# A change to a kernel

A Trainium2 kernel in raw Bass. Each change is traced through the code before it is run; then its result is given, and at the end why.

## The inputs

From the reference program:

~~~python
kernel_name = 'mk_flamingo_gated_d2_seqx_r8_d053f9'
~~~

The reference program's inputs, by name, type and shape:

~~~text
x: float32 [2, 512, 128]
ctx_1024: float32 [2, 77, 128]
g_xattn: float32 [2]
g_ffn: float32 [2]
L0_xattn_Wq: float32 [128, 512]
L0_xattn_Wkv: float32 [128, 1024]
L0_xattn_Wout: float32 [512, 128]
L0_xattn_gm: float32 [128]
L0_xattn_bm: float32 [128]
L0_xattn_gl: float32 [128]
L0_xattn_bl: float32 [128]
L0_ffn_w1: float32 [512, 128]
L0_ffn_conv_w: float32 [512, 1, 3]
L0_ffn_conv_b: float32 [512]
L0_ffn_w2: float32 [128, 512]
L1_xattn_Wq: float32 [128, 128]
L1_xattn_bq: float32 [128]
L1_xattn_Wk: float32 [128, 128]
L1_xattn_bk: float32 [128]
L1_xattn_Wv: float32 [128, 128]
L1_xattn_bv: float32 [128]
L1_xattn_Wo: float32 [128, 128]
L1_xattn_bo: float32 [128]
L1_ffn_gate_w: float32 [8, 128]
L1_ffn_wg: float32 [8, 64, 128]
L1_ffn_wu: float32 [8, 64, 128]
L1_ffn_wd: float32 [8, 128, 64]
L1_ffn_sg: float32 [64, 128]
L1_ffn_su: float32 [64, 128]
L1_ffn_sd: float32 [128, 64]
~~~

## The kernel

This version passes the check below. Parts that the changes do not touch are left out, as marked.

~~~python
from contextlib import ExitStack
import numpy as np
import concourse.bass as bass
from concourse import mybir
F32 = mybir.dt.float32
F32R = mybir.dt.float32r
BF16 = mybir.dt.bfloat16
U32 = mybir.dt.uint32
ALU = mybir.AluOpType
ACT = mybir.ActivationFunctionType
AX = mybir.AxisListType
P = 128
D = 128
B = 2
S = 512
C = 77
QT = S // P
NT = B * QT
H0, DH0 = 8, 64
IN0 = H0 * DH0
KEYS0 = S + C
KP = 5 * P
KEVEN = KEYS0 + 1
KA = 296
K0 = 512 - KA
HID = 512
HC = HID // P
H1, DH1 = 16, 8
HH = H1 // 2
E1, F1 = 8, 64
MH = E1 * F1
MT = MH + F1
EPS = 1e-5
MAGIC = float(1.5 * 2 ** 23)
SLOTS = 3
COLS = ["gl", "bl", "gm", "bm", "bq", "bqs", "bk", "bks", "bv", "gx0", "gx1", "gf0", "gf1"]
CONV_W = len(COLS)
CONV_B = CONV_W + 3 * HC
NCOL = CONV_B + HC + 1
K_ID, K_ONE, K_IOTA, K_MASK = 0, P, 2 * P, 2 * P + E1
K_CQ = K_MASK + H1
K_SQ = K_CQ + S
K_CK = K_SQ + S
K_SK = K_CK + C
NCONST = K_SK + C
def steps():
    def attention(b):
        out = []
        for h in range(H0):
            units = [("u", b, h, qt) for qt in range(QT)]
            out += units[:2]
            if h + 1 < H0:
                out += [("q", b, (h + 1) // 2)] * (h % 2) + [("k", b, h + 1)]
            if (b, h) == (0, 2):
                out += [("s", b)]
            out += units[2:3] + ([("o", b, h - 1)] if h else []) + units[3:]
        return out
    def begin(b):
        return [("x0", b), ("q", b, 0), ("k", b, 0)]
    def values(b):
        return [("v", b, j) for j in range(3)]
    def rest(b):
        out = [("o", b, H0 - 1), ("-",), ("f1", b)] + [("f2", b, c) for c in range(HC)]
        out += [("f3", b, t) for t in range(QT)] + [("f4", b, t) for t in range(QT)]
        out += [("a3", b), ("a1", b), ("a2", b)]
        out += [("a4", b, t, h) for t in range(QT) for h in range(2)] + [("-",), ("-",)]
        out += [("a6", b), ("-",), ("m1", b), ("m3", b)]
        out += [("m2", b, t) for t in range(QT)] + [("m4", b, t) for t in range(QT)]
        return out
    def spread(few, many):
        out, done = [], 0
        for n, item in enumerate(many):
            out.append(item)
            until = (n + 1) * len(few) // len(many)
            out += few[done:until]
            done = until
        return out
    few = [item for item in rest(0) if item != ("-",)]
    one, two = attention(0), attention(1)
    return (begin(0) + values(0) + one[:-3] + begin(1) + one[-3:] + two[:2] + values(1)
            + spread(few, two[2:]) + [("-",)] * 4 + rest(1))
STEPS = steps()
AT = {item: n for n, item in enumerate(STEPS) if item != ("-",)}
REAL = [item for item in STEPS if item != ("-",)]
NTH = {item: n for n, item in enumerate(REAL)}
EAGER = ("q", "k", "v", "u", "o", "a4")
def upto(item):
    return sum(x[0] == item[0] for x in REAL[:NTH[item] + 1])
def mega_kernel(nc, x, ctx, ctxT, cols, wq, wk, wv, wout, w1T, w2T, l1w, bo, wgu, wdT, const, out):
    stack = ExitStack()
    with stack:
        def sb(name, shape, dt=F32):
            return stack.enter_context(nc.sbuf_tensor(name, shape, dt))
        def sem(name):
            return stack.enter_context(nc.semaphore(name))
        slots = [stack.enter_context(nc.psum_tensor(f"slot{i}", [P, 2 * 512], F32)) for i in range(SLOTS)]
        accs = [stack.enter_context(nc.psum_tensor(f"acc{i}", [P, 512], F32)) for i in range(2)]
        X = sb("X", [P, NT, D])
        CT = sb("CT", [C, B, D])
        CTT = sb("CTT", [P, B, C])
        COL = sb("COL", [P, NCOL])
        WQ = sb("WQ", [P, IN0])
        WK = sb("WK", [P, H0, P])
        WV = sb("WV", [P, IN0])
        WOUT = sb("WOUT", [P, H0, D])
        W1 = sb("W1", [P, HID])
        W2 = sb("W2", [P, HC, D])
        L1W = sb("L1W", [P, 6, D])
        BO = sb("BO", [1, D])
        WGU = sb("WGU", [P, 2 * MT + E1])
        WD = sb("WD", [P, 5, D])
        K = sb("K", [P, NCONST])
        ident, ones = K[:, K_ID:K_ID + P], K[:, K_ONE:K_ONE + P]
        identb = sb("identb", [P, P], BF16)
        bnx = sb("bnx", [P, 4, NT, 6])
        mvx = sb("mvx", [P, 4, NT, 2])
        vex = sb("vex", [P, 4, NT])
        bnc = sb("bnc", [C, B, 6])
        mvc = sb("mvc", [C, B, 2])
        vec = sb("vec", [C, B])
        mhalf = sb("mhalf", [P, NT])
        tg = sb("tg", [P, 4])
        ws = sb("ws", [P, 2, 4])
        cw = sb("cw", [P, 3 * HC])
        g2 = sb("g2", [P, 1])
        aq = sb("aq", [P, NT, 4])
        aq2 = sb("aq2", [P, NT, 4])
        nm0 = sb("nm0", [P, SLOTS])
        sum0 = sb("sum0", [P, B, H0, QT])
        rec0 = sb("rec0", [P, B, H0, QT])
        mx1 = sb("mx1", [P, 4, HH])
        rec1 = sb("rec1", [P, NT, H1])
# ... lines 133 to 139 left out
        XN = sb("XN", [P, NT, D])
        CN = sb("CN", [C, B, D])
        LT = sb("LT", [P, B, KEVEN])
        XQT = X2T = X3T = LT[:, :, 0:S]
        Q = sb("Q", [P, 2, 2, S], F32R)
        KH = sb("KH", [P, 2, KEVEN], F32R)
        KL = sb("KL", [P, 2, KEVEN], F32R)
        V = sb("V", [P, 5, H0, 2, DH0], F32R)
        PR = sb("PR", [P, SLOTS, KP])
        PH = sb("PH", [P, 2, 5, 2 * P], F32R)
        PL = sb("PL", [P, 2, 5, 2 * P], F32R)
        OT = sb("OT", [P, 2, S])
        X1 = sb("X1", [P, NT, D])
        X2 = X
        W1Q = sb("W1Q", [P, HID])
        W2Q = sb("W2Q", [P, HC * D], BF16)
        YC = sb("YC", [P, HC, S])
        TH = sb("TH", [P, 2, S])
        QM = sb("QM", [P, 2, HID])
        QB = sb("QB", [P, 4, HID], BF16)
        QBT = sb("QBT", [P, 2, HID], BF16)
        RC = sb("RC", [P, 2, S])
        Q1 = sb("Q1", [P, S])
        K1 = sb("K1", [P, B, C])
        KBD = sb("KBD", [P, H1, C])
# ... lines 165 to 170 left out
        HB = TH
        SHT = sb("SHT", [P, QT, F1])
        HM = sb("HM", [P, QT, MT])
        HT = sb("HT", [P, 2, KP])
        Y = X
# ... lines 176 to 218 left out
        rounded = sem("rounded")
        qb_ready = sem("qb_ready")
        qbt_ready = sem("qbt_ready")
        f_done = sem("f_done")
        x2_ready = sem("x2_ready")
        x2t_ready = sem("x2t_ready")
        q1_ready = sem("q1_ready")
        kv1_ready = sem("kv1_ready")
        shifted = sem("shifted")
        exp1_ready = sem("exp1_ready")
        p1_turned = sem("p1_turned")
        pt1_ready = sem("pt1_ready")
        pv1_done = sem("pv1_done")
        a1_ready = sem("a1_ready")
        a1t_ready = sem("a1t_ready")
        ya_done = sem("ya_done")
        x3_ready = sem("x3_ready")
        x3t_ready = sem("x3t_ready")
        logits_copied = sem("logits_copied")
        logits_ready = sem("logits_ready")
        exps_ready = sem("exps_ready")
        shared_tanh = sem("shared_tanh")
        shared_ready = sem("shared_ready")
        weights_ready = sem("weights_ready")
        gate_tanh = sem("gate_tanh")
        hid_ready = sem("hid_ready")
        hidw_ready = sem("hidw_ready")
        ht_ready = sem("ht_ready")
        ym_done = sem("ym_done")
        y_ready = sem("y_ready")
        block = stack.enter_context(nc.Block())
        heads_out = [item for item in REAL if item[0] == "o"]
        def value_chunks(j):
            return [(0, 2 * j, P), (1, 2 * j + 1, P)] if j < 2 else [(0, 4, C)]
        def last_read(item):
            n = upto(item)
            return {"u": (pt_ready, n), "x0": (lt_ready, 2 * n), "v": (v_ready, 2 * n - n // 3), "q": (q_ready, 2 * n), "k": (k_ready, n),
                    "s": (wmean_ready, n), "o": (o_added, QT * n), "f1": (xqt_ready, n), "f2": (conv_done, n),
                    "f3": (rounded, n), "f4": (x2_ready, n), "a3": (kv1_ready, n), "a1": (x2t_ready, n),
                    "a2": (q1_ready, n), "a4": (a1_ready, n), "a6": (x3_ready, n), "m1": (x3t_ready, n),
                    "m3": (shared_ready, n), "m2": (hid_ready, n), "m4": (y_ready, n)}[item[0]]
        def slot(item):
            return slots[NTH[item] % SLOTS]
        def col(name):
            return COL[:, COLS.index(name):COLS.index(name) + 1]
        def walk(stages, late, ahead=None):
            for i in range(len(STEPS) + 4):
                due = [(n, f, STEPS[i - k]) for n, f in enumerate(stages) for k in range(min(i + 1, 5))
                       if i - k < len(STEPS) and STEPS[i - k] != ("-",)
                       and k == (late[n] if STEPS[i - k][0] == "u" else n)]
                if i < len(STEPS) and STEPS[i][0] not in EAGER:
                    due.sort(key=lambda d: (0, d[0]) if d[2][0] == "u" else (1, -d[0]))
                due.sort(key=lambda d: d[2][0] != "u" or d[0] != ahead)
                for n, f, item in due:
                    f(item)
        @block.sync
        def _(sp):
            xv = x.rearrange("(t p) d -> p t d", p=P)
            for b in range(B):
                sp.dma_start(X[:, b * QT:(b + 1) * QT, :], xv[:, b * QT:(b + 1) * QT, :]).then_inc(ld[f"x{b}"], 16)
            sp.dma_start(WV[:], wv).then_inc(ld["wv"], 16)
            sp.dma_start(WK[:], wk.rearrange("p (h c) -> p h c", h=H0)).then_inc(ld["wk"], 16)
            sp.dma_start(W2[:], w2T.rearrange("(c p) d -> p c d", p=P)).then_inc(ld["ffn"], 16)
            sp.dma_start(W1[:], w1T).then_inc(ld["ffn"], 16)
            sp.dma_start(WOUT[:], wout.rearrange("(h p) d -> p h d", p=P)).then_inc(ld["wout"], 16)
            sp.dma_start(L1W[:], l1w.rearrange("p (k d) -> p k d", d=D)).then_inc(ld["l1"], 16)
            sp.dma_start(BO[:], bo).then_inc(ld["l1"], 16)
            sp.dma_start(CTT[:], ctxT.rearrange("p (b c) -> p b c", b=B)).then_inc(ld["l1"], 16)
            sp.dma_start(WGU[:], wgu).then_inc(ld["moe"], 16)
            sp.dma_start(WD[:], wdT.rearrange("(c p) d -> p c d", p=P)).then_inc(ld["moe"], 16)
            ov = out.rearrange("(t p) d -> t p d", p=P)
            for t in range(NT):
                sp.wait_ge(y_ready, t + 1)
                sp.dma_start(ov[t], Y[:, t, :]).then_inc(stored, 16)
            sp.wait_ge(stored, 16 * NT)
        @block.gpsimd
        def _(pool):
            pool.memset(mhalf[:], -0.5).then_inc(pool_const, 1)
            pool.memset(LT[:, :, KEYS0:KEVEN], 0.0).then_inc(lt_pad, 1)
            pool.memset(PR[:], 0.0).then_inc(pad_ready, 1)
            pool.wait_ge(pool_const, 1)
            def rstd(n, b):
                r = slice(b * QT, (b + 1) * QT)
                pool.wait_ge(var_ready[n], b + 1)
                pool.tensor_tensor(vex[:, n, r], vex[:, n, r], mhalf[:, r], ALU.pow).then_inc(rstd_ready[n], 1)
            rstd(0, 0)
            pool.wait_ge(varc_ready, 1)
            pool.tensor_tensor(vec[:], vec[:], mhalf[0:C, 0:B], ALU.pow).then_inc(rstdc_ready, 1)
            rstd(0, 1)
            for item in REAL:
                if item[0] == "o" and item[2] == H0 - 1:
                    rstd(1, item[1])
                if item[0] == "f4" and item[2] == QT - 1:
                    rstd(2, item[1])
                if item[0] == "a6":
                    rstd(3, item[1])
                if item[0] == "m2":
                    _, b, t = item
                    m = b * QT + t
                    pool.wait_ge(weights_ready, b + 1)
                    pool.wait_ge(hid_ready, m + 1)
                    hm = HM[:, m % QT, 0:MH].rearrange("p (e f) -> p e f", e=E1)
                    pool.tensor_tensor(hm, hm, cwt[:, m, :].unsqueeze(2).broadcast_to([P, E1, F1]),
                                       ALU.mult).then_inc(hidw_ready, 1)
        @block.tensor
        def _(pe):
            def turn(dst, src, p=P):
                return pe.transpose(dst, src, ident[0:p, 0:p])
            def turn_tiles(W, b, n):
                for t in range(QT):
                    pe.wait_ge(xn_ready[n], b * QT + t + 1)
                    mm = turn(W[:, t * P:(t + 1) * P], XN[:, b * QT + t, :])
                return mm
            def front(item):
                kind, b = item[0], item[1]
                W = slot(item)
# ... lines 335 to 361 left out
                elif kind == "u":
                    _, b, h, qt = item
                    g = b * H0 + h
                    pe.wait_ge(q_ready, 2 * (g // 2 + 1))
                    pe.wait_ge(k_ready, g + 1)
# ... lines 367 to 377 left out
                elif kind == "s":
                    pe.wait_ge(wsum_ready, 2)
                    mm = pe.matmul(W[:, 0:2], ones, ws[:, 0, 0:2], start=True, stop=True)
                elif kind == "f1":
                    mm = turn_tiles(W, b, 1)
                elif kind == "f2":
                    c = item[2]
                    pe.wait_ge(xqt_ready, b + 1)
                    pe.wait_ge(w1q_ready, 1)
                    mm = pe.matmul(W[:, 0:S], W1Q[:, c * P:(c + 1) * P], XQT[:, b, :], start=True, stop=True)
                elif kind == "f3":
                    t = item[2]
                    for c in range(HC):
                        pe.wait_ge(silu_ready, upto(("f2", b, c)))
                        mm = turn(W[:, c * P:(c + 1) * P], YC[:, c, t * P:(t + 1) * P])
                elif kind == "f4":
# ... lines 394 to 396 left out
                    Wb = W[:, 0:256].bitcast(BF16)
                    for c in range(HC):
                        mm = pe.transpose(Wb[:, c * P:(c + 1) * P], QB[:, (n - 1) % 4, c * P:(c + 1) * P], identb[:])
                elif kind == "a3":
# ... lines 401 to 435 left out
                elif kind == "m4":
                    m = b * QT + item[2]
                    pe.wait_ge(hidw_ready, m + 1)
                    pe.wait_ge(shared_ready, b + 1)
                    for c in range(HC):
                        turn(W[:, c * P:(c + 1) * P], HM[:, m % QT, c * P:(c + 1) * P])
                    mm = turn(W[0:F1, 512:512 + P], HM[:, m % QT, MH:MT])
                mm.then_inc(front_done, 1)
            def back(item):
                kind, b = item[0], item[1]
                W = slot(item)
# ... lines 447 to 453 left out
                elif kind == "f4":
                    n = upto(item)
                    pe.wait_ge(qbt_ready, n)
                    pe.wait_ge(w2q_ready, 1)
                    for c in range(HC):
                        mm = pe.matmul(W[:, 512:512 + D], QBT[:, (n - 1) % 2, c * P:(c + 1) * P],
                                       W2Q[:, c * D:(c + 1) * D], start=(c == 0), stop=(c == HC - 1))
                    mm.then_inc(f_done, 1)
                elif kind == "a4":
                    n = upto(item)
                    pe.wait_ge(exp1_ready, n)
                    for h in range(HH):
                        mm = turn(W[0:C, h * P:(h + 1) * P], S1[:, (n - 1) % 3, h * C:(h + 1) * C])
                    mm.then_inc(p1_turned, 1)
                elif kind == "a6":
                    pe.wait_ge(a1t_ready, b + 1)
                    for t in range(QT):
                        o = W[:, 512 + t * D:512 + (t + 1) * D]
                        pe.matmul(o, A1T[:, t * P:(t + 1) * P], L1W[:, 5, :], start=True, stop=False)
                        mm = pe.matmul(o, ones[0:1, :], BO[:], start=False, stop=True)
                    mm.then_inc(ya_done, 1)
                elif kind == "m4":
                    n = upto(item)
                    pe.wait_ge(ht_ready, 2 * n)
                    o = W[:, 640:640 + D]
                    for c in range(HC):
                        pe.matmul(o, HT[:, (n - 1) % 2, c * P:(c + 1) * P], WD[:, c, :], start=(c == 0), stop=False)
                    pe.matmul(o, HT[0:F1, (n - 1) % 2, MH:MH + P], WD[0:F1, 4, :],
                              start=False, stop=True).then_inc(ym_done, 1)
            def tail(item):
                kind, b = item[0], item[1]
                if kind == "u" and item[3] % 2:
                    _, b, h, qt = item
                    n, g = upto(item), b * H0 + h
                    pe.wait_ge(v_ready, 5 * (b + 1))
                    pe.wait_ge(pt_ready, n)
                    if qt == 1 and g >= 2:
                        pe.wait_ge(ot_ready, g - 1)
                    o = accs[g % 2][:, (qt - 1) * P:(qt + 1) * P]
                    s = (n // 2 - 1) % 2
                    for c in range(5):
                        r = P if c < 4 else C
                        v = V[0:r, c, h, :, :].rearrange("p k d -> p (k d)")
                        pe.matmul(o, v, PH[0:r, s, c, :], start=(c == 0), stop=False)
                        mm = pe.matmul(o, v, PL[0:r, s, c, :], start=False, stop=(c == 4))
                    mm.then_inc(pv_done, 1)
                elif kind == "a4":
                    _, b, t, h = item
                    n = upto(item)
                    pe.wait_ge(pt1_ready, n)
                    for e in range(HH):
                        he = h * HH + e
                        mm = pe.matmul(slot(item)[:, e * (DH1 + 1):(e + 1) * (DH1 + 1)],
                                       PT1[:, (n - 1) % 2, e * P:(e + 1) * P], V1[:, b, he, :], start=True, stop=True)
                    mm.then_inc(pv1_done, 1)
            walk((front, back, tail), (0, 2, 3), ahead=1)
        @block.scalar
        def _(act):
            act.dma_start(K[:], const).then_inc(ld["const"], 16)
            act.dma_start(COL[:], cols).then_inc(ld["cols"], 16)
            act.dma_start(CT[:], ctx.rearrange("(b c) d -> c b d", b=B)).then_inc(ld["ctx"], 16)
            act.dma_start(WQ[:], wq).then_inc(ld["wq"], 16)
            act.wait_ge(ld["cols"], 16)
            act.activation(tg[:], COL[:, COLS.index("gx0"):COLS.index("gx0") + 4], ACT.Tanh).then_inc(gates_ready, 1)
            def first(item):
                kind, b = item[0], item[1]
                W, n = slot(item), upto(item)
                if kind == "u":
                    act.wait_ge(max_ready, n)
                    if n == 1:
                        act.wait_ge(pad_ready, 1)
                    if n > SLOTS:
                        act.wait_ge(prob_turned, n - SLOTS)
                    s, qt = (n - 1) % SLOTS, item[3]
                    act.activation(PR[:, s, 0:KEYS0], W[:, K0:K0 + KEYS0], ACT.Exp, bias=nm0[:, s:s + 1],
                                   accum_out=sum0[:, b, item[2], qt:qt + 1]).then_inc(prob_ready, 1)
                    return
                if kind in ("o", "s", "a2", "a3"):
                    return
                act.wait_ge(front_done, NTH[item] + 1)
                if kind == "x0":
                    act.activation(LT[:, b, 0:S], W[:, 0:S], ACT.Identity, bias=col("bl"),
                                   scale=col("gl")).then_inc(lt_ready, 1)
                    act.activation(LT[:, b, S:KEYS0], W[:, S:KEYS0], ACT.Identity, bias=col("bm"),
                                   scale=col("gm")).then_inc(lt_ready, 1)
                elif kind == "v":
                    if b == 1:
                        act.wait_ge(pv_done, 2 * H0)
                    for n2, c, r in value_chunks(item[2]):
                        act.activation(V[0:r, c, :, 0, :], W[0:r, n2 * 512:n2 * 512 + 512], ACT.Copy).then_inc(v_upper, 1)
                elif kind == "q":
                    if n > 2:
                        act.wait_ge(prob_turned, 8 * (n - 2))
                    for e in range(2):
                        r = slice(e * DH0, (e + 1) * DH0)
                        act.activation(Q[r, (n - 1) % 2, e, :], W[r, 0:S], ACT.Copy,
                                       scale=float(DH0) ** 0.5).then_inc(q_upper, 1)
                elif kind == "k":
                    if n > 2:
                        act.wait_ge(prob_turned, QT * (n - 2))
                    act.activation(KH[:, (n - 1) % 2, :], W[:, K0:K0 + KEVEN], ACT.Copy).then_inc(k_upper, 1)
                elif kind == "f1":
                    act.activation(XQT[:, b, :], W[:, 0:S], ACT.Copy).then_inc(xqt_ready, 1)
                elif kind == "f2":
                    c = item[2]
                    act.wait_ge(conv_scaled, 1)
# ... lines 560 to 583 left out
                elif kind == "m3":
                    act.wait_ge(logits_copied, n)
                    act.activation(SHT[:], W[:, :].rearrange("p (t c) -> p t c", t=QT)[:, :, 0:F1], ACT.Tanh,
                                   scale=0.5).then_inc(shared_tanh, 1)
                    act.wait_ge(logits_ready, n)
                    r = slice(b * QT, (b + 1) * QT)
                    act.activation(lg[:, r, :], lg[:, r, :], ACT.Exp).then_inc(exps_ready, 1)
                elif kind == "m2":
                    if n > 2:
                        act.wait_ge(hid_ready, n - 2)
                    act.activation(HB[:, (n - 1) % 2, :], W[:, 0:MH], ACT.Tanh, scale=0.5).then_inc(gate_tanh, 1)
                elif kind == "m4":
                    if n > 2:
                        act.wait_ge(ym_done, n - 2)
                    act.activation(HT[:, (n - 1) % 2, 0:MH], W[:, 0:MH], ACT.Copy).then_inc(ht_ready, 1)
                    act.activation(HT[0:F1, (n - 1) % 2, MH:MH + P], W[0:F1, MH:MH + P],
                                   ACT.Copy).then_inc(ht_ready, 1)
            def second(item):
                kind, b = item[0], item[1]
                W, n = slot(item), upto(item)
                if kind == "u":
                    act.wait_ge(prob_turned, n)
                    if n > 4:
                        act.wait_ge(pv_done, (n - 1) // 2 - 1)
                    qt = item[3]
                    act.activation(PH[:, (n - 1) // 2 % 2, :, qt % 2 * P:(qt % 2 + 1) * P], W[:, 0:KP],
                                   ACT.Copy).then_inc(pt_upper, 1)
                elif kind == "f2":
                    c = item[2]
                    act.wait_ge(conv_done, n)
                    if n > 2:
                        act.wait_ge(silu_ready, n - 2)
                    act.activation(TH[:, (n - 1) % 2, :], YC[:, c, :], ACT.Tanh, scale=0.5).then_inc(tanh_done, 1)
                elif kind == "a4":
                    act.wait_ge(p1_turned, n)
                    if n > 2:
                        act.wait_ge(pv1_done, n - 2)
                    act.activation(PT1[:, (n - 1) % 2, :], W[0:C, :], ACT.Copy).then_inc(pt1_ready, 1)
            def third(item):
                if item[0] == "u" and item[3] == QT - 1:
                    n = upto(item) // QT
                    act.wait_ge(pv_done, 2 * n)
                    if n > 2:
                        act.wait_ge(front_done, NTH[heads_out[n - 3]] + 1)
                    act.activation(OT[:, (n - 1) % 2, :], accs[(n - 1) % 2][:, :], ACT.Copy).then_inc(ot_ready, 1)
            walk((first, second, third), (1, 2, 4))
        @block.vector
        def _(dve):
            steps_done = [0]
            def link(ins):
                steps_done[0] += 1
                ins.then_inc(dve_step, 1)
                dve.wait_ge(dve_step, steps_done[0])
            def link_all(instructions):
                for ins in instructions:
                    steps_done[0] += 1
                    ins.then_inc(dve_step, 1)
                dve.wait_ge(dve_step, steps_done[0])
            def stats(n, src, m):
                link(dve.bn_stats(bnx[:, n, m, :], src[:, m, :]))
                return dve.bn_aggr(mvx[:, n, m, :], bnx[:, n, m, :])
            def all_stats(n, src, b):
                tiles = range(b * QT, (b + 1) * QT)
                link_all([dve.bn_stats(bnx[:, n, m, :], src[:, m, :]) for m in tiles])
                link_all([dve.bn_aggr(mvx[:, n, m, :], bnx[:, n, m, :]) for m in tiles])
            def variance(n, b, twice=False):
                r = slice(b * QT, (b + 1) * QT)
                s1, s2 = (1.0 + EPS, EPS * EPS) if twice else (1.0, EPS)
                dve.tensor_scalar(vex[:, n, r], mvx[:, n, r, 1], s1, s2, ALU.mult, ALU.add).then_inc(var_ready[n], 1)
            def normalise(n, src, m, out, signal):
                return dve.tensor_scalar(out, src[:, m, :], mvx[:, n, m, 0:1], vex[:, n, m:m + 1],
                                         ALU.subtract, ALU.mult).then_inc(signal, 1)
            dve.wait_ge(ld["x0"], 16)
            link_all([dve.bn_stats(bnx[:, 0, m, :], X[:, m, :]) for m in range(QT)])
            link_all([dve.bn_aggr(mvx[:, 0, m, :], bnx[:, 0, m, :]) for m in range(QT)])
            variance(0, 0, twice=True)
            dve.wait_ge(ld["ctx"], 16)
            link_all([dve.bn_stats(bnc[:, b, :], CT[:, b, :]) for b in range(B)])
            link_all([dve.bn_aggr(mvc[:, b, :], bnc[:, b, :]) for b in range(B)])
            dve.tensor_scalar(vec[:], mvc[:, :, 1], EPS, None, ALU.add).then_inc(varc_ready, 1)
            dve.wait_ge(rstd_ready[0], 1)
            for m in range(QT):
                normalise(0, X, m, XN[:, m, :], xn_ready[0])
            dve.wait_ge(rstdc_ready, 1)
            for b in range(B):
                dve.tensor_scalar(CN[:, b, :], CT[:, b, :], mvc[:, b, 0:1], vec[:, b:b + 1],
                                  ALU.subtract, ALU.mult).then_inc(cn_ready, 1)
            dve.wait_ge(ld["x1"], 16)
            link_all([dve.bn_stats(bnx[:, 0, m, :], X[:, m, :]) for m in range(QT, NT)])
            link_all([dve.bn_aggr(mvx[:, 0, m, :], bnx[:, 0, m, :]) for m in range(QT, NT)])
            variance(0, 1, twice=True)
            def first(item):
                kind, b = item[0], item[1]
                W, n = slot(item), upto(item)
                r = slice(b * QT, (b + 1) * QT)
                if kind in ("x0", "f1", "f4", "a1", "a6", "m1", "m4"):
                    return
                dve.wait_ge(front_done, NTH[item] + 1)
                if kind == "v":
                    for n2, c, rows in value_chunks(item[2]):
                        dve.wait_ge(v_upper, 5 * b + c + 1)
                        hi = V[0:rows, c, :, 0, :].bitcast(F32)
                        w = W[0:rows, n2 * 512:n2 * 512 + 512].rearrange("p (h d) -> p h d", h=H0)
                        dve.tensor_tensor(V[0:rows, c, :, 1, :], w, hi, ALU.subtract).then_inc(v_ready, 1)
                elif kind == "q":
# ... lines 689 to 704 left out
                elif kind == "o":
# ... lines 706 to 709 left out
                    dve.wait_ge(gates_ready, 1)
                    link(dve.tensor_scalar(rec, rec, tg[:, 0:1], None, ALU.mult))
                    if n > 1:
                        dve.wait_ge(o_added, QT * (n - 1))
                    for t in range(QT):
                        m = b * QT + t
                        dve.scalar_tensor_tensor(out=X1[:, m, :], in0=W[:, t * D:(t + 1) * D], scalar=rec[:, t:t + 1],
                                                 in1=(X1 if h else X)[:, m, :], op0=ALU.mult,
                                                 op1=ALU.add).then_inc(o_added, 1)
                    if h == H0 - 1:
                        dve.wait_ge(o_added, QT * n)
                        all_stats(1, X1, b)
                        variance(1, b)
                elif kind == "s":
# ... lines 724 to 728 left out
                    link_all([dve.tensor_scalar(w, w, ws[:, 1, 2 + k:3 + k], MAGIC, ALU.mult, ALU.add)
                              for k, w in enumerate((W1[:], w2f))])
                    link_all([dve.tensor_scalar(w, w, MAGIC, 1.0, ALU.subtract, ALU.min) for w in (W1[:], w2f)])
                    dve.tensor_scalar(W1Q[:], W1[:], -1.0, None, ALU.max).then_inc(w1q_ready, 1)
                    dve.tensor_scalar(W2Q[:], w2f, -1.0, None, ALU.max).then_inc(w2q_ready, 1)
                    dve.tensor_scalar(cw[:], COL[:, CONV_W:CONV_W + 3 * HC], ws[:, 1, 0:1], None,
                                      ALU.mult).then_inc(conv_scaled, 1)
                    dve.wait_ge(gates_ready, 1)
                    link(dve.tensor_tensor(g2[:], tg[:, 2:3], ws[:, 1, 1:2], ALU.mult))
                elif kind == "f2":
                    c = item[2]
                    y = YC[:, c, :]
# ... lines 741 to 745 left out
                elif kind == "f3":
# ... lines 747 to 750 left out
                    link(dve.reciprocal(a[:, 1:2], a[:, 0:1]))
                    dve.tensor_scalar(a[:, 2:3], a[:, 1:2], 127.0 / 2, None, ALU.mult).then_inc(scale_ready, 1)
                    link(dve.tensor_scalar(a[:, 3:4], a[:, 0:1], 1.0 / 127, g2[:, 0:1], ALU.mult, ALU.mult))
                elif kind == "a3":
# ... lines 755 to 757 left out
                    link_all([dve.scalar_tensor_tensor(out=RC[:, k, 0:C], in0=W[:, k * P:k * P + C],
                                                       scalar=col(("bk", "bks")[k]), in1=K[:, o:o + C],
                                                       op0=ALU.add, op1=ALU.mult) for k, o in enumerate((K_CK, K_SK))])
                    link(dve.tensor_tensor(K1[:, b, :], RC[:, 0, 0:C], RC[:, 1, 0:C], ALU.add))
                    dve.tensor_tensor(KBD[:], K1[:, b, :].unsqueeze(1).broadcast_to([P, H1, C]),
                                      K[:, K_MASK:K_MASK + H1].unsqueeze(2).broadcast_to([P, H1, C]),
                                      ALU.mult).then_inc(kv1_ready, 1)
                elif kind == "a2":
                    link_all([dve.scalar_tensor_tensor(out=RC[:, k, :], in0=W[:, k * S:(k + 1) * S],
                                                       scalar=col(("bq", "bqs")[k]), in1=K[:, o:o + S],
                                                       op0=ALU.add, op1=ALU.mult) for k, o in enumerate((K_CQ, K_SQ))])
                    dve.tensor_tensor(Q1[:, :], RC[:, 0, :], RC[:, 1, :], ALU.add).then_inc(q1_ready, 1)
                elif kind == "a4":
# ... lines 771 to 807 left out
                elif kind == "m2":
# ... lines 809 to 812 left out
                    dve.tensor_tensor(HM[:, m % QT, 0:MH], HM[:, m % QT, 0:MH], W[:, MH:2 * MH], ALU.mult).then_inc(hid_ready, 1)
            def second(item):
                kind, b = item[0], item[1]
                W, n = slot(item), upto(item)
                if kind == "x0" and b == 0:
                    dve.wait_ge(rstd_ready[0], 2)
                    for m in range(QT, NT):
                        normalise(0, X, m, XN[:, m, :], xn_ready[0])
                    dve.wait_ge(ld["const"], 16)
                    dve.tensor_copy(identb[:], ident).then_inc(identb_ready, 1)
                elif kind == "k" and n == 3:
                    dve.wait_ge(ld["ffn"], 32)
                    dve.tensor_reduce(ws[:, 0, 0:1], W1[:], AX.X, ALU.add,
# ... lines 826 to 828 left out
                elif kind == "u":
# ... lines 830 to 832 left out
                    dve.tensor_tensor(PL[:, s, :, cols2], W[:, 0:KP].rearrange("p (c q) -> p c q", c=5),
                                      PH[:, s, :, cols2].bitcast(F32), ALU.subtract).then_inc(pt_ready, 1)
                elif kind == "f2":
                    c = item[2]
                    dve.wait_ge(tanh_done, n)
                    dve.scalar_tensor_tensor(out=YC[:, c, :], in0=TH[:, (n - 1) % 2, :], scalar=1.0,
                                             in1=YC[:, c, :], op0=ALU.add, op1=ALU.mult).then_inc(silu_ready, 1)
                elif kind == "f3":
                    dve.wait_ge(rounded, n)
                    if n > 4:
                        dve.wait_ge(qbt_ready, n - 4)
                    dve.tensor_scalar(QB[:, (n - 1) % 4, :], QM[:, (n - 1) % 2, :], MAGIC, None,
                                      ALU.subtract).then_inc(qb_ready, 1)
                elif kind == "f4":
# ... lines 847 to 860 left out
                    dve.wait_ge(x3_ready, n)
                    all_stats(3, X3, b)
                    variance(3, b)
                elif kind == "m4":
                    m = b * QT + item[2]
                    dve.wait_ge(ym_done, n)
                    dve.scalar_tensor_tensor(out=Y[:, m, :], in0=W[:, 640:640 + D], scalar=tg[:, 3:4],
                                             in1=X3[:, m, :], op0=ALU.mult, op1=ALU.add).then_inc(y_ready, 1)
            def third(item):
                kind, b = item[0], item[1]
                n = upto(item)
                tiles = range(b * QT, (b + 1) * QT)
                r = slice(b * QT, (b + 1) * QT)
                if kind == "o" and item[2] == H0 - 1:
                    dve.wait_ge(rstd_ready[1], b + 1)
                    link_all([dve.tensor_scalar(XN[:, m, :], X1[:, m, :], mvx[:, 1, m, 0:1], vex[:, 1, m:m + 1],
                                                ALU.subtract, ALU.mult) for m in tiles])
                    xn = XN[:, r, :]
                    link(dve.tensor_reduce(aq[:, r, 0], xn, AX.X, ALU.max, apply_absolute_value=True))
                    link(dve.tensor_scalar(aq[:, r, 0], aq[:, r, 0], 1e-5, None, ALU.max))
                    link(dve.reciprocal(aq[:, r, 1], aq[:, r, 0]))
                    link_all([dve.tensor_scalar(aq[:, r, 2], aq[:, r, 1], 127.0, None, ALU.mult),
                              dve.tensor_scalar(aq[:, r, 3], aq[:, r, 0], 1.0 / 127, None, ALU.mult)])
                    link_all([dve.tensor_scalar(XN[:, m, :], XN[:, m, :], aq[:, m, 2:3], MAGIC,
                                                ALU.mult, ALU.add) for m in tiles])
                    for m in tiles:
                        dve.tensor_scalar(XN[:, m, :], XN[:, m, :], MAGIC, aq[:, m, 3:4],
                                          ALU.subtract, ALU.mult).then_inc(xn_ready[1], 1)
                elif kind == "f4" and item[2] == QT - 1:
                    dve.wait_ge(rstd_ready[2], b + 1)
                    for m in tiles:
                        normalise(2, X2, m, XN[:, m, :], xn_ready[2])
                elif kind == "a4":
                    m, h = b * QT + item[2], item[3]
                    dve.wait_ge(pv1_done, n)
                    o = slot(item)[:, 0:HH * (DH1 + 1)].rearrange("p (h d) -> p h d", h=HH)
                    rec = rec1[:, m, h * HH:(h + 1) * HH]
                    link(dve.reciprocal(rec, o[:, :, DH1]))
                    dve.tensor_tensor(A1[:, item[2], h * HH * DH1:(h + 1) * HH * DH1].rearrange("p (h d) -> p h d", h=HH),
                                      o[:, :, 0:DH1], rec.unsqueeze(2).broadcast_to([P, HH, DH1]),
                                      ALU.mult).then_inc(a1_ready, 1)
                elif kind == "a6":
                    dve.wait_ge(rstd_ready[3], b + 1)
                    for m in tiles:
                        normalise(3, X3, m, XN[:, m, :], xn_ready[3])
            walk((first, second, third), (0, 2, 3))
def constants():
    k = np.zeros((P, NCONST), np.float32)
    k[:, K_ID:K_ID + P] = np.eye(P)
    k[:, K_ONE:K_ONE + P] = 1.0
    k[:, K_IOTA:K_IOTA + E1] = np.arange(E1)
    k[:, K_MASK:K_MASK + H1] = np.arange(P)[:, None] // DH1 == np.arange(H1)[None]
    inv_freq = (1.0 / 10000.0 ** (np.arange(0, DH1, 2, dtype=np.float32) / np.float32(DH1))).astype(np.float32)
    half = DH1 // 2
    row = np.arange(P) % DH1
    sign = np.where(row < half, -1.0, 1.0).astype(np.float32)[:, None]
    for n, cos, sin in ((S, K_CQ, K_SQ), (C, K_CK, K_SK)):
        t = np.arange(n, dtype=np.float32) / np.float32(n)
        angle = ((np.float32(10.0) * t)[None, :] * inv_freq[row % half][:, None]).astype(np.float32)
        k[:, cos:cos + n] = np.cos(angle)
        k[:, sin:sin + n] = np.sin(angle) * sign
    return k
def kernel(**inputs):
    import concourse.bacc as bacc
    from concourse.bass_utils import run_bass_kernel_spmd
    a = {n: np.asarray(v) for n, v in inputs.items()}
    swap = np.arange(P) // DH1 * DH1 + (np.arange(P) + DH1 // 2) % DH1
    l1 = {n: a[f"L1_xattn_{n}"] for n in ("Wq", "Wk", "Wv", "Wo", "bq", "bk", "bv", "bo")}
    row = {"gl": a["L0_xattn_gl"], "bl": a["L0_xattn_bl"], "gm": a["L0_xattn_gm"], "bm": a["L0_xattn_bm"],
           "bq": l1["bq"], "bqs": l1["bq"][swap], "bk": l1["bk"], "bks": l1["bk"][swap], "bv": l1["bv"]}
    for n, src, i in (("gx0", "g_xattn", 0), ("gx1", "g_xattn", 1), ("gf0", "g_ffn", 0), ("gf1", "g_ffn", 1)):
        row[n] = np.broadcast_to(a[src][i], (P,))
    cols = np.concatenate([
        np.stack([row[n] for n in COLS], 1),
        a["L0_ffn_conv_w"].reshape(HC, P, 3).transpose(1, 0, 2).reshape(P, 3 * HC),
        a["L0_ffn_conv_b"].reshape(HC, P).T,
        np.full((P, 1), MAGIC, np.float32)], 1)
    ffn = {n: a[f"L1_ffn_{n}"] for n in ("gate_w", "wg", "wu", "wd", "sg", "su", "sd")}
    arrays = {
        "x": a["x"].reshape(NT * P, D), "ctx": a["ctx_1024"].reshape(B * C, D),
        "ctxT": a["ctx_1024"].transpose(2, 0, 1).reshape(D, B * C), "cols": cols,
        "wq": a["L0_xattn_Wq"],
        "wk": np.repeat(a["L0_xattn_Wkv"][:, :IN0].reshape(D, H0, 1, DH0), 2, 2).reshape(D, H0 * P),
        "wv": a["L0_xattn_Wkv"][:, IN0:],
        "wout": np.repeat(a["L0_xattn_Wout"].reshape(H0, 1, DH0, D), 2, 1).reshape(H0 * P, D),
        "w1T": a["L0_ffn_w1"].T, "w2T": a["L0_ffn_w2"].T,
        "l1w": np.concatenate([l1["Wq"].T, l1["Wq"][swap].T, l1["Wk"].T, l1["Wk"][swap].T,
                               l1["Wv"].T, l1["Wo"].T], 1),
        "bo": l1["bo"].reshape(1, D),
        "wgu": np.concatenate([ffn["wg"].reshape(MH, D).T, ffn["wu"].reshape(MH, D).T,
                               ffn["sg"].T, ffn["su"].T, ffn["gate_w"].T], 1),
# ... lines 952 to 957 left out
    args = [nc.dram_tensor(n, v.shape, mybir.dt.from_np(v.dtype), kind="ExternalInput").ap()
            for n, v in arrays.items()]
    args.append(nc.dram_tensor("out_0", (NT * P, D), F32, kind="ExternalOutput").ap())
# ... lines 961 to 964 left out
~~~

## The check

Each version is built for the chip and then run in the instruction-level simulator with its race detector on. The run must end, and the outputs must be finite and agree with the reference within bounds. A version can fail by a data race, a semaphore race, a deadlock, NaN or inf, wrong values, a read of memory that it has not written, or a refusal by the build. The simulator fills memory that was never written with NaN and refuses most reads of bytes that still belong to an earlier tile. The race detector takes semaphore waits and drains, with what follows from them, as order. Queue order serves between TensorE's matmuls and transposes, except in the row-tile case below; on another engine it does not order a compute instruction's write after an earlier compute instruction's read, whatever the distance. It also counts as data races, when nothing orders them, two engines on one PSUM bank and 32-partition quadrant, reads included; two matmuls from different row tiles of one tiling mode into one bank and quadrant; and two Pool instructions in which different Q7 cores both read or both write the same 16 partitions, the cores being counted from each operand's start partition. A wait on an engine's compute instruction covers its earlier compute instructions. Most reads of SBUF or PSUM bytes last written under another tensor's name are refused, padding included.

## Change 1, to the kernel above

~~~diff
--- before.py
+++ after.py
@@ -60,7 +60,7 @@
     def values(b):
         return [("v", b, j) for j in range(3)]
     def rest(b):
-        out = [("o", b, H0 - 1), ("-",), ("f1", b)] + [("f2", b, c) for c in range(HC)]
+        out = [("o", b, H0 - 1), ("-",), ("-",), ("f1", b)] + [("f2", b, c) for c in range(HC)]
         out += [("f3", b, t) for t in range(QT)] + [("f4", b, t) for t in range(QT)]
         out += [("a3", b), ("a1", b), ("a2", b)]
         out += [("a4", b, t, h) for t in range(QT) for h in range(2)] + [("-",), ("-",)]
@@ -75,15 +75,16 @@
             out += few[done:until]
             done = until
         return out
-    few = [item for item in rest(0) if item != ("-",)]
+    few = rest(0)[:3] + [item for item in rest(0)[3:] if item != ("-",)]
     one, two = attention(0), attention(1)
     return (begin(0) + values(0) + one[:-3] + begin(1) + one[-3:] + two[:2] + values(1)
-            + spread(few, two[2:]) + [("-",)] * 4 + rest(1))
+            + spread(few, two[2:]) + [("-",)] * 5 + rest(1))
 STEPS = steps()
 AT = {item: n for n, item in enumerate(STEPS) if item != ("-",)}
 REAL = [item for item in STEPS if item != ("-",)]
 NTH = {item: n for n, item in enumerate(REAL)}
 EAGER = ("q", "k", "v", "u", "o", "a4")
+LATE = ("q", "k", "o", "v")
 def upto(item):
     return sum(x[0] == item[0] for x in REAL[:NTH[item] + 1])
 def mega_kernel(nc, x, ctx, ctxT, cols, wq, wk, wv, wout, w1T, w2T, l1w, bo, wgu, wdT, const, out):
@@ -261,13 +262,21 @@
             return slots[NTH[item] % SLOTS]
         def col(name):
             return COL[:, COLS.index(name):COLS.index(name) + 1]
-        def walk(stages, late, ahead=None):
-            for i in range(len(STEPS) + 4):
-                due = [(n, f, STEPS[i - k]) for n, f in enumerate(stages) for k in range(min(i + 1, 5))
-                       if i - k < len(STEPS) and STEPS[i - k] != ("-",)
-                       and k == (late[n] if STEPS[i - k][0] == "u" else n)]
+        def walk(stages, late, shift, ahead=None, busy=0):
+            for i in range(len(STEPS) + 5):
+                due = []
+                for n, f in enumerate(stages):
+                    for k in range(min(i + 1, 6)):
+                        if i - k >= len(STEPS) or STEPS[i - k] == ("-",):
+                            continue
+                        item = STEPS[i - k]
+                        lag = late[n] if item[0] == "u" else n + shift * (item[0] in LATE)
+                        if k == lag:
+                            due.append((n, f, item))
                 if i < len(STEPS) and STEPS[i][0] not in EAGER:
                     due.sort(key=lambda d: (0, d[0]) if d[2][0] == "u" else (1, -d[0]))
+                elif busy and i < len(STEPS) and not (i and STEPS[i - shift][0] == "u"):
+                    due.sort(key=lambda d: d[2][0] != "u")
                 due.sort(key=lambda d: d[2][0] != "u" or d[0] != ahead)
                 for n, f, item in due:
                     f(item)
@@ -506,7 +515,7 @@
                         mm = pe.matmul(slot(item)[:, e * (DH1 + 1):(e + 1) * (DH1 + 1)],
                                        PT1[:, (n - 1) % 2, e * P:(e + 1) * P], V1[:, b, he, :], start=True, stop=True)
                     mm.then_inc(pv1_done, 1)
-            walk((front, back, tail), (0, 2, 3), ahead=1)
+            walk((front, back, tail), (0, 2, 3), 0, ahead=1)
         @block.scalar
         def _(act):
             act.dma_start(K[:], const).then_inc(ld["const"], 16)
@@ -626,7 +635,7 @@
                     if n > 2:
                         act.wait_ge(front_done, NTH[heads_out[n - 3]] + 1)
                     act.activation(OT[:, (n - 1) % 2, :], accs[(n - 1) % 2][:, :], ACT.Copy).then_inc(ot_ready, 1)
-            walk((first, second, third), (1, 2, 4))
+            walk((first, second, third), (1, 2, 4), 1, ahead=1)
         @block.vector
         def _(dve):
             steps_done = [0]
@@ -903,7 +912,7 @@
                     dve.wait_ge(rstd_ready[3], b + 1)
                     for m in tiles:
                         normalise(3, X3, m, XN[:, m, :], xn_ready[3])
-            walk((first, second, third), (0, 2, 3))
+            walk((first, second, third), (1, 2, 2), 1)
 def constants():
     k = np.zeros((P, NCONST), np.float32)
     k[:, K_ID:K_ID + P] = np.eye(P)
~~~

### Trace

1. The diff, in order.
 - `rest`: a second `("-",)` after `("o", b, H0 - 1)`.
 - `few`: keeps those two dashes for b=0, so `spread` interleaves 38 entries instead of 36. `NTH`, and so the slot, of some of the interleaved items moves.
 - `[("-",)] * 5` in place of 4 before `rest(1)`.
 - `LATE = ("q", "k", "o", "v")` is new.
 - `walk`: range +5, k up to 5, `shift` for LATE items, `busy` (always 0).
 - PE: lags (0,2,3), shift 0, ahead=1, as before.
 - ACT: lags (1,2,4), shift 1, and now ahead=1.
 - DVE: lags for `u` from (0,2,3) to (1,2,2), shift 1.
 No buffer, shape or semaphore is added. Program order on PE, ACT and DVE changes, and with `NTH` the slots and the waits taken from it.

2. Are items lost from the walk? The largest lag is 4 for `u` on ACT and 2+1=3 for LATE items. `range(min(i + 1, 6))` covers k up to 5, and `len(STEPS) + 5` flushes the last item. `STEPS[i - shift]` sits behind `busy`, which is 0. Each stage of each item is emitted once, and items of one kind keep their order, so the `upto` counts still name the right instructions.

3. The `u` chain at step i. PE puts `back(u[i-2])` first. Its prob_ready comes from ACT `first` at step i-1, which waits `max_ready` from DVE `first`, now also at step i-1. DVE needs `front_done` of that unit, given by PE at step i-2. ACT at step i now leads with `second(u[i-2])`, `act.wait_ge(prob_turned, n)`, given by PE's leading instruction of step i. DVE `second(u[i-2])` subtracts PH after that copy. PE's tail at i needs `pt_ready` for u[i-3], DVE step i-1. No cycle here.

4. Does the new ACT order block on PH? `act.wait_ge(pv_done, (n - 1) // 2 - 1)`: for n=5 it needs 1, pair 0 (units 1,2). Unit 2's tail comes 3 steps after it. Unit 5 lies at least 3 steps after unit 2 and its copy 2 more. It can be met. PH[0] is free when pv_done is 1, and PL follows the ACT copy.

5. Slots. `last_read` of an item is reached at lag 2 at most: `pt_ready` at 2, `a1_ready` at 2, LATE kinds at 1. A slot returns after three real items, thus at least three steps, so PE front at i needs only work of step i-1 or before. The dashes add distance only. The moved `NTH` is used by all engines through `slot(item)`. The slot wait itself is partly left out (front).

6. Values for b=1. Let u(1,0,1) be at step j; v0, v1, v2 are at j+1, j+2, j+3. PE tail of u(1,0,1) is at j+3 and waits `v_ready` 10. ACT and DVE now do v2 at j+4, one step past PE. Is that a deadlock? PE step j+3 runs front(v2) before the tail, since `v` is EAGER and stage 0 sorts first. ACT step j+4 has `first(v2)` only: `second` would need a unit at j+2, which is v1, and j+4 is k(1,1), handled a step later. The wait `pv_done` 16 is met by the tail of u(0,7,3), located at j-2, on PE step j+1. DVE at j+4 has no unit at j+3 or j+2 either. Both reach v2 while PE stands at the tail, v_ready becomes 10, and PE goes on. The suspicion closes on that order.
 For b=0 the sequence x0,q,k,v,v,v,u,u gives tail of u(0,0,1) at 10 and v2 at 6 on DVE.

7. K and Q. k(h+1) is followed by at least u2, u3 before u(h+1,0), so its DVE stage at k+1 precedes PE's need at k+3. KH reuse: n=3 (head 2) waits `prob_turned` 4, head 0 complete; that back ran before. q n=3 waits 8, heads 0 and 1: q(4) stands after u1 of head 3, long past. Both are satisfiable and protect the same ring entries.

8. The outputs `o`. At h=7 of b=1 (few items aside) u(6,3),u0,u1,u2,o(6) puts o 4 steps after the unit. PE front(o) waits for ACT `third` of the same step. That ACT step needs PE back (ahead of front) and `max_ready` of u[i-1], now DVE step i, which needs front_done from PE step i-1. `pv_done` comes from PE step i-1. It runs through.

9. o(b,7) now has DVE `first` at +1, which does `variance(1, b)`, and `third` at +3 with `rstd_ready[1]`. f1 needs `xn_ready[1]`. For b=1: o,-,-,f1, so f1 is at +3, equal to DVE's step; at a non-EAGER step stage 2 goes early and waits only for Pool. For b=0: o at j+6, dashes at j+8 and j+10, f1 at j+12. Pool takes rstd(1) in REAL order with nothing unmet in front. XN[b] was last read by PE turns of x0, whose front_done DVE has passed.

10. `k` n=3 with `second` at lag 2 makes the weight sums. ("s",0) is in head 2, at least 7 steps after k(0,2). `wsum_ready` 2 arrives first. f2 lies in few, after w1q.

11. Non-late work beside units. a4 at step i: DVE `first` at lag 0 precedes `first(u[i-1])`; it needs PE front(a4), which follows only back(u[i-2]). ACT's a4 exp needs that DVE work, then takes u[i-1]. No loop. m3, a two-way exchange between ACT and DVE, comes after unit stages on both; those need PE work of step i-1 or the leading back. Its middle lines are left out.

12. Races by reordering. nm0[s]: unit n's max needs front_done of n; PE before that passed pt_ready of n-3, hence after exp n-3. V, at b=1: ACT waits pv_done 16, DVE waits v_upper. accs: tail waits `ot_ready` g-1. LT as XQT: ACT f1 waits front_done(f1), and PE's q, k, v reads of that b are earlier in PE completion order. The Trainium skill says matmuls start and complete in program order. PSUM banks: v chunk c is read by DVE after v_upper c+1, while ACT is on the other bank or another slot. X1 adds wait `o_added`.

13. Weighing: the order changes are covered by semaphore counts. The riskiest is the v2 stage a step behind PE's tail, closed by front(v2) preceding the tail and by ACT and DVE having nothing at j+4 that needs PE beyond it. Left-out waits in front, first and second leave a residue of doubt. The forecast is a pass.

Verdict before the run: it passes the check (chance of passing: 88 in 100).

### Result

The version passed the check.

## Why change 1 passed

A near version deadlocked:

~~~text
DeadlockException: Deadlock detected!
simulate(): machine quiescent with 28 timeline(s) still parked — deadlock:
  core 0 I-1028: parked on SemWait { wait: SyncWait { sync_type: semaphore, id: 128, ant_name: Some("xn_ready1"), wait_mode: sem_ge_imm, wait_value: Some(1), wait_reg: None }, receive_overhead_ns: 29 }
  core 0 I-2859: parked on SemWait { wait: SyncWait { sync_type: semaphore, id: 116, ant_name: Some("front_done"), wait_mode: sem_ge_imm, wait_value: Some(69), wait_reg: None }, receive_overhead_ns: 8 }
[cut]
~~~

From that version to this one:

~~~diff
--- before.py
+++ after.py
@@ -61,5 +61,5 @@
         return [("v", b, j) for j in range(3)]
     def rest(b):
-        out = [("o", b, H0 - 1), ("-",), ("f1", b)] + [("f2", b, c) for c in range(HC)]
+        out = [("o", b, H0 - 1), ("-",), ("-",), ("f1", b)] + [("f2", b, c) for c in range(HC)]
         out += [("f3", b, t) for t in range(QT)] + [("f4", b, t) for t in range(QT)]
         out += [("a3", b), ("a1", b), ("a2", b)]
@@ -76,5 +76,5 @@
             done = until
         return out
-    few = [item for item in rest(0) if item != ("-",)]
+    few = rest(0)[:3] + [item for item in rest(0)[3:] if item != ("-",)]
     one, two = attention(0), attention(1)
     return (begin(0) + values(0) + one[:-3] + begin(1) + one[-3:] + two[:2] + values(1)
@@ -263,5 +263,5 @@
         def col(name):
             return COL[:, COLS.index(name):COLS.index(name) + 1]
-        def walk(stages, late, shift, ahead=None):
+        def walk(stages, late, shift, ahead=None, busy=0):
             for i in range(len(STEPS) + 5):
                 due = []
@@ -276,4 +276,6 @@
                 if i < len(STEPS) and STEPS[i][0] not in EAGER:
                     due.sort(key=lambda d: (0, d[0]) if d[2][0] == "u" else (1, -d[0]))
+                elif busy and i < len(STEPS) and not (i and STEPS[i - shift][0] == "u"):
+                    due.sort(key=lambda d: d[2][0] != "u")
                 due.sort(key=lambda d: d[2][0] != "u" or d[0] != ahead)
                 for n, f, item in due:
@@ -514,5 +516,5 @@
                                        PT1[:, (n - 1) % 2, e * P:(e + 1) * P], V1[:, b, he, :], start=True, stop=True)
                     mm.then_inc(pv1_done, 1)
-            walk((front, back, tail), (0, 2, 4), 0, ahead=1)
+            walk((front, back, tail), (0, 2, 3), 0, ahead=1)
         @block.scalar
         def _(act):
@@ -634,5 +636,5 @@
                         act.wait_ge(front_done, NTH[heads_out[n - 3]] + 1)
                     act.activation(OT[:, (n - 1) % 2, :], accs[(n - 1) % 2][:, :], ACT.Copy).then_inc(ot_ready, 1)
-            walk((first, second, third), (1, 2, 5), 1, ahead=1)
+            walk((first, second, third), (1, 2, 4), 1, ahead=1)
         @block.vector
         def _(dve):
~~~

The place most easily broken is ("f1", 0). PE's `pe.wait_ge(xn_ready[n], b * QT + t + 1)` there needs value 1, which comes from DVE `third` of ("o", 0, 7). With shift 1 that stage runs 3 steps after `o`.

In the near version `few` has 36 entries against 47 in `two[2:]`. The order is k(1,1), u(1,0,2), o, u(1,0,3), f1, so with `o` at step s, f1 is at s+2. At s+3 DVE lists `second` of u(1,0,3) ahead of `third(o)`. That `second` needs the ACT copy, and the copy waits for `prob_turned`. PE gives it in `back` at s+3, behind the f1 where it is parked. This closes a cycle. The message fits: `xn_ready1` at 1, and `front_done` 69, since f1 is item 68 there. The second wait is likely ACT's `first(f1)`; the cut message does not name the engines.

Here `few = rest(0)[:3] + ...` keeps two dashes, 38 entries in all. The order is o, u(1,0,3), dash, u, dash, u, f1, so f1 is at s+6 and PE has done its `back` of s+3 long before. For b=1, `o, -, -, f1` puts both on step 3 with no units around. The kernel before the change had f1 at s+2 too, but DVE's `third(o)` also at s+2, with no unit copy due. The rule comes from the code's waits and in-order issue.

On a chip. No chip run of this version is shown, and a pass in the simulator leaves that open.

The trace in hindsight. The forecast was right. Step 9 decided it: it placed `o` at j+6 and f1 at j+12, against `third` at +3, and both distances recount correctly. It did not show the cycle that a shorter distance makes, through DVE's `second` of the unit between them, and step 13 called v2 the riskiest place instead. The run settles the v2 doubt of steps 6 and 13 for the simulator. Step 5 (slot wait), step 11 (m3 and the a4 stages) and the nm0 part of step 12 leaned on lines that are left out.

To carry over. When a change delays one engine's stage in a software pipeline, recount the step distance to each consumer on the other engines, in the interleaved order too, and check which waits the delayed engine issues before the producer.
